# A change to a kernel

A Trainium2 kernel in raw Bass. Each change is traced through the code before it is run; then its result is given, and at the end why.

## The inputs

From the reference program:

~~~python
kernel_name = 'mk_gnn_ffn_d1_gnn_r64_a5ac6f'
~~~

The reference program's inputs, by name, type and shape:

~~~text
x: float32 [10000, 512]
src: int32 [2500]
dst: int32 [2500]
edge_attr_128: float32 [2500, 128]
L0_gnn_W1: float32 [512, 640]
L0_gnn_b1: float32 [512]
L0_gnn_W2: float32 [512, 512]
L0_gnn_b2: float32 [512]
L0_gnn_W_ih: float32 [1536, 512]
L0_gnn_W_hh: float32 [1536, 512]
L0_gnn_b_ih: float32 [1536]
L0_gnn_b_hh: float32 [1536]
L0_gnn_gamma: float32 [512]
L0_gnn_beta: float32 [512]
L0_gnn_run_mean: float32 [512]
L0_gnn_run_var: float32 [512]
L0_ffn_Wg: float32 [512, 8]
L0_ffn_bg: float32 [8]
L0_ffn_W1: float32 [8, 512, 32]
L0_ffn_b1: float32 [8, 32]
L0_ffn_W2: float32 [8, 32, 512]
L0_ffn_b2: float32 [8, 512]
L0_ffn_Ws1: float32 [512, 32]
L0_ffn_bs1: float32 [32]
L0_ffn_Ws2: float32 [32, 512]
L0_ffn_bs2: float32 [512]
~~~

## The kernel

This version passes the check below. Parts that the changes do not touch are left out, as marked.

~~~python
import concourse.bass as bass
from concourse import mybir
F32 = mybir.dt.float32
F32R = mybir.dt.float32r
I32 = mybir.dt.int32
U32 = mybir.dt.uint32
ALU = mybir.AluOpType
ACT = mybir.ActivationFunctionType
# ... lines 9 to 16 stand in the diff
    E = R * EC
# ... lines 18 to 26 stand in the diff
    V = HS + NE + 1
    SUP = 4
    NSUP = EC // SUP
# ... lines 30 to 36 stand in the diff
    assert SUP % GS == 0
    cursor = [(nc.sbuf_base + 63) // 64 * 64]
    def place(name, shape, dt=F32):
        size = 4
        for n in shape[1:]:
            size *= n
        at = cursor[0]
        cursor[0] = (at + size + 31) // 32 * 32
        return nc.alloc_sbuf_tensor_at(name, list(shape), dt, offset=at)
# ... lines 46 to 50 left out
        at = cursor[0] - (size + 31) // 32 * 32
# ... lines 52 to 63 left out
    f1_lo, f1_raw = place_low("f1_lo", [P, DK, F1])
    region_f2 = cursor[0]
    f2_hi = place("f2_hi", [P, KF, D], F32R)
    f2_lo, f2_raw = place_low("f2_lo", [P, KF - 1, D])
    region_a = cursor[0]
    whh_hi = place("whh_hi", [P, DK, G3], F32R)
    whh_lo, whh_raw = place_low("whh_lo", [P, DK, G3])
    region_b = cursor[0]
    bank = [nc.alloc_psum_tensor(f"bank{k}", [P, 512], F32) for k in range(8)]
    def sem(name):
        return nc.alloc_semaphore(name)
    def wait_from(eng, s, n):
        if not isinstance(n, int) or n > 0:
            eng.wait_ge(s, n)
    held = {e: sem(f"held_{e}") for e in ("pool", "dve")}
    cursor[0] = region_f
    same = place("same", [R, SUP, SW], F32R)
    paired = place("paired", [R, GE, 8, 8])
    group_paired = place("group_paired", [R, NSUP, SUP, SUP])
    assert cursor[0] <= region_f2
    cursor[0] = region_f2
    msg_hi = place("msg_hi", [R, SUP, D], F32R)
    assert cursor[0] <= region_a
    cursor[0] = region_a
# ... lines 88 to 91 left out
    xs = place("xs", [R, SUP, D])
    row_i = place("row_i", [R, SW], I32)
    b2_row = place("b2_row", [R, D])
    assert cursor[0] <= region_b
# ... lines 96 to 101 stand in the diff
    a_lo = place("a_lo", [P, DK, SW], F32R)
    region_g = cursor[0]
    g_out = place("g_out", [R, GS, G3])
    region_bias = cursor[0]
    ig_bias = place("ig_bias", [R, G3])
    src_i = place("src_i", [R, EC], I32)
# ... lines 108 to 113 stand in the diff
    node_init = place("node_init", [R, NT], I32)
# ... lines 115 to 117 left out
    nm_e = place("nm_e", [R, SUP])
# ... lines 119 to 139 stand in the diff
    region_e = cursor[0]
    m_hi = place("m_hi", [P, K1, SW], F32R)
    m_lo, m_raw = place_low("m_lo", [P, K1, SW])
    r_hi = place("r_hi", [P, DK, SW], F32R)
# ... lines 144 to 151 stand in the diff
    b2_in = sem("b2_in")
    dst_in = sem("dst_in")
    consts = sem("consts")
    iotas = sem("iotas")
# ... lines 156 to 163 left out
    f1_in = sem("f1_in")
    f2_in = sem("f2_in")
    f2_set = sem("f2_set")
# ... lines 167 to 172 left out
    whh_hi_done = sem("whh_hi_done")
    whh_lo_done = sem("whh_lo_done")
# ... lines 175 to 179 left out
    row_in = sem("row_in")
    dst_f_done = sem("dst_f_done")
    table_init = sem("table_init")
    xs_in = [sem(f"xs_in{j}") for j in range(SUP)]
# ... lines 184 to 189 left out
    t_e = sem("t_e")
# ... lines 191 to 202 left out
    same_done = sem("same_done")
    agg = sem("agg")
    a_hi_done = sem("a_hi_done")
# ... lines 206 to 213 stand in the diff
    all_dst_in = sem("all_dst_in")
# ... lines 215 to 221 stand in the diff
    table_in = sem("table_in")
    w1v = w1t.rearrange("(k p) n -> p k n", p=P)
# ... lines 224 to 242 stand in the diff
    assert FIRST % UNROLL == 0
    cursor[0] = region_e
    slot_at = place("slot_at", [R, 2], I32)
# ... lines 246 to 254 left out
    neg_mean = {k: place(f"neg_mean{k}", [R, 1]) for k in (1, 2)}
# ... lines 256 to 261 stand in the diff
    hn_raw = place("hn_raw", [R, 2, D])
# ... lines 263 to 279 left out
    hid = place("hid", [R, 2, KF * P])
    extra = place("extra", [R, V])
# ... lines 282 to 294 left out
    hid_set = sem("hid_set")
# ... lines 296 to 357 left out
        def first(self, k):
            return isinstance(self.i, int) and self.t + k == 0
# ... lines 360 to 397 left out
    def turn(pe, to, rows_of, chunks):
        for k in range(chunks):
            last = pe.transpose(to[:, k * R:(k + 1) * R], rows_of[:, k * P:(k + 1) * P], ident[0:R, 0:R])
        return last
    def turn_h(pe, p):
# ... lines 403 to 422 stand in the diff
            def attributes(g):
                wait_from(sp, l1, DK * g)
                sp.dma_start(m_raw[:, K1 - 1, :], attr_t[:, g * SW:(g + 1) * SW]).then_inc(attr_in, 16)
            def destinations(g):
                sp.wait_ge(same_done, SUP * g)
# ... lines 428 to 434 stand in the diff
            sp.dma_start(w1_raw[:, 3:K1, :], w1v[:, 3:K1, :]).then_inc(w1_in[1], 16)
            sp.wait_ge(xs_in[SUP - 1], 16)
# ... lines 437 to 444 stand in the diff
                sp.dma_start(bn_cols[:, n, :], of.rearrange("(p k) -> p k", p=P)).then_inc(bn_in, 16)
            for k in range(DK):
# ... lines 447 to 452 stand in the diff
            sp.dma_start(slot_of_node[0:N, :].rearrange("(p t) o -> p (t o)", t=NT), node_init[:, :])\
                .then_inc(table_init, 16)
            destinations(1)
            sp.wait_ge(bn_step, 5)
            sp.dma_start(bn_rows.rearrange("n (p k) -> p n k", p=P), bn_cols[:, 0:2, :]).then_inc(bn_out, 16)
# ... lines 458 to 465 stand in the diff
            for g in range(1, NSUP - 1):
# ... lines 467 to 473 left out
            sp.wait_ge(l2, EC)
            sp.wait_ge(msg_done, EC)
            for t in range(2):
                sp.dma_start(xt[:, t, :], x_tiles[:, t, :]).then_inc(x_in[t], 16)
            for k in range(DK):
                sp.dma_start(whh_raw[:, k, :], whhv[:, k, :]).then_inc(whh_in[k], 16)
# ... lines 480 to 490 stand in the diff
            for j in range(SUP):
                store(SUP * (NSUP - 1) + j)
# ... lines 493 to 505 stand in the diff
                pool.wait_ge(rs_ready, g + 1)
                pool.tensor_tensor(nmr_e[:, :], nm_e[:, :], rs_e[:, :], ALU.mult).then_inc(nmr_ready, 1)
            def enter(c):
# ... lines 509 to 519 stand in the diff
                               pattern=[[-1, P]], channel_multiplier=1).then_inc(consts, 1)
            pool.memset(minus_half[:, :], -0.5).then_inc(consts, 1)
            pool.iota(node_init[:, :], pattern=[[0, NT]], base=E, channel_multiplier=1).then_inc(iotas, 1)
            pool.iota(is_lo[:, :], pattern=[[0, 2]], base=0, channel_multiplier=1,
                      allow_small_or_imprecise_dtypes=True).then_inc(is_lo_step, 1)
# ... lines 525 to 546 stand in the diff
            pool.wait_ge(bn_step, 2)
            pool.tensor_tensor(bn_gamma, bn_gamma, bn_var, ALU.mult).then_inc(bn_step, 1)
            pool.wait_ge(bn_step, 3)
            pool.tensor_tensor(bn_mean, bn_mean, bn_gamma, ALU.mult).then_inc(bn_step, 1)
            pool.wait_ge(bn_step, 4)
            pool.tensor_tensor(bn_beta, bn_beta, bn_mean, ALU.subtract).then_inc(bn_step, 1)
            entered = 0
# ... lines 554 to 570 stand in the diff
                return act.activation(hi, raw, ACT.Copy)
            def normalise(g):
                act.wait_ge(nmr_ready, g + 1)
                for j in range(SUP):
                    act.activation(xs[:, j, :], xs[:, j, :], ACT.Identity, bias=nmr_e[:, j:j + 1],
# ... lines 576 to 645 left out
# ... lines 646 to 654 stand in the diff
            def lo_of(lo, raw, hi):
                return dve.tensor_tensor(lo, raw, hi.bitcast(F32), ALU.subtract)
            def stats(g):
                wait_from(dve, nmr_ready, g)
                for j in range(SUP):
                    dve.wait_ge(xs_in[j], 16 * (g + 1))
# ... lines 661 to 670 left out
            def transposed_lo(g, j):
                dve.wait_ge(t_hi, SUP * g + j + 1)
                dve.tensor_tensor(m_lo[:, 0:DK, j * R:(j + 1) * R],
                                  bank[2 + j % 2][:, 0:DK * R].rearrange("p (k r) -> p k r", k=DK),
                                  m_hi[:, 0:DK, j * R:(j + 1) * R].bitcast(F32), ALU.subtract).then_inc(t_lo, 1)
            def layer1(g, b):
                dve.wait_ge(r_hi_done, DK * g + b + 1)
                lo_of(r_lo[:, b, :], r_raw[:, b, :], r_hi[:, b, :]).then_inc(r_lo_done, 1)
            def compare(g):
                dve.wait_ge(row_in, 16 * (g + 1))
                wait_from(dve, agg, DK * g)
                for i in range(SUP):
                    dve.tensor_scalar(same[:, i, :], row_i[:, :], dst_f[:, SUP * g + i:SUP * g + i + 1], None,
                                      ALU.is_equal).then_inc(same_done, 1)
            def messages(g, j):
                dve.wait_ge(l2, SUP * g + j + 1)
                wait_from(dve, agg, DK * g)
# ... lines 688 to 698 left out
            def sums_lo(g):
                for f in range(DK):
                    dve.wait_ge(a_hi_done, DK * g + f + 1)
# ... lines 702 to 776 stand in the diff
# ... lines 777 to 781 left out
            lo_of(w2_lo[:, :, :], w2_raw[:, :, :], w2_hi[:, :, :]).then_inc(w2_lo_done, 1)
            dve.wait_ge(dst_in, 16)
# ... lines 784 to 795 stand in the diff
# ... lines 796 to 803 left out
            dve.tensor_tensor(ig_bias[:, 0:2 * D], ig_bias[:, 0:2 * D], ig_bhh[:, :], ALU.add).then_inc(bias_done, 1)
# ... lines 805 to 815 stand in the diff
                for b in range(DK):
                    layer1(g, b)
                    if g == 1:
# ... lines 819 to 824 stand in the diff
# ... lines 825 to 839 left out
            dve.tensor_scalar(is_lo[:, 0:1], is_lo[:, 0:1], float(2 * V), None, ALU.is_lt).then_inc(is_lo_step, 1)
            dve.wait_ge(is_lo_step, 3)
            dve.tensor_tensor(is_lo[:, 0:1], is_lo[:, 0:1], is_lo[:, 1:2], ALU.mult).then_inc(is_lo_step, 1)
            dve.wait_ge(is_lo_step, 4)
            dve.tensor_scalar(is_lo[:, 1:2], is_lo[:, 0:1], -1.0, 1.0, ALU.mult, ALU.add).then_inc(is_lo_step, 1)
# ... lines 845 to 877 stand in the diff
        @block.tensor
        def _(pe):
            def transposes(g, j):
                pe.wait_ge(h_e, SUP * g + j + 1)
                wait_from(pe, t_lo, SUP * g + j - 1)
                for k in range(DK):
                    last = pe.transpose(bank[2 + j % 2][:, k * R:(k + 1) * R], xs[:, j, k * P:(k + 1) * P],
# ... lines 885 to 921 left out
            def sums(g):
                pe.wait_ge(same_done, SUP * (g + 1))
                pe.wait_ge(msg_lo_done, SUP * (g + 1))
                for f in range(DK):
                    wait_from(pe, a_lo_done, DK * g + f - 1)
                    n = 0
                    for i in range(SUP):
                        for m in (msg_hi, msg_lo):
                            last = pe.matmul(bank[4 + f % 2][:, 0:SW], m[:, i, f * P:(f + 1) * P], same[:, i, :],
                                             start=n == 0, stop=n == 2 * SUP - 1)
                            n += 1
                    last.then_inc(agg, 1)
            def product(g, j):
                if j == 0:
# ... lines 936 to 943 stand in the diff
                            pe.wait_ge(wih_lo_done, k + 1)
                        for a, w in ((a_hi, wih_hi), (a_hi, wih_lo), (a_lo, wih_hi)):
                            last = pe.matmul(to[0:R, :], a[:, k, j * R:(j + 1) * R], w[:, k, q * D:(q + 1) * D],
# ... lines 947 to 971 left out
            for j in range(SUP - 1):
# ... lines 973 to 978 stand in the diff
        def _(sp):
            def store(t, s):
                at = t if isinstance(t, int) else sp.snap(t)
# ... lines 982 to 999 left out
        def _(pool):
            def gather(p, k):
                s, t = p.slot(k), p.t
                pool.tensor_copy(slot_at[:, s:s + 1], node_slot[:, bass.ds(t + k, 1)]).then_inc(slot_copied, 1)
                pool.wait_ge(slot_copied, t + k + 1).then_inc(held["pool"], 1)
                pool.indirect_dma_start(out=gates[:, s, :], out_offset=None, in_=gates_in,
                                        in_offset=bass.IndirectOffsetOnAxis(ap=slot_at[:, s:s + 1], axis=0),
                                        ).then_inc(gates_loaded[s], 16)
# ... lines 1008 to 1018 left out
            def body(p):
# ... lines 1020 to 1041 left out
                if p.has(2):
                    norm(p, 2, 1)
                    if p.has(0):
                        pool.wait_ge(n_pre_done, t + 1)
                        pool.wait_ge(r_pre_done, t + 1)
# ... lines 1047 to 1068 stand in the diff
            def body(p):
# ... lines 1070 to 1268 left out
def kernel(x, src, dst, edge_attr_128, L0_gnn_W1, L0_gnn_b1, L0_gnn_W2, L0_gnn_b2, L0_gnn_W_ih, L0_gnn_W_hh,
           L0_gnn_b_ih, L0_gnn_b_hh, L0_gnn_gamma, L0_gnn_beta, L0_gnn_run_mean, L0_gnn_run_var, L0_ffn_Wg,
           L0_ffn_bg, L0_ffn_W1, L0_ffn_b1, L0_ffn_W2, L0_ffn_b2, L0_ffn_Ws1, L0_ffn_bs1, L0_ffn_Ws2, L0_ffn_bs2):
    import numpy as np
    import concourse.bacc as bacc
    from concourse.bass_utils import run_bass_kernel_spmd
    rows, edge_tiles, sup = 125, 20, 4
# ... lines 1276 to 1291 stand in the diff
            for k, v in arrays.items()]
    out = nc.dram_tensor("out", tuple(np.asarray(x).shape), F32, kind="ExternalOutput").ap()
    gnn_ffn(nc, *args, out)
    result = run_bass_kernel_spmd(nc, [arrays], core_ids=[0])
    return result.results[0]["out"]
~~~

## The check

Each version is built for the chip and then run in the instruction-level simulator with its race detector on. The run must end, and the outputs must be finite and agree with the reference within bounds. A version can fail by a data race, a semaphore race, a deadlock, NaN or inf, wrong values, a read of memory that it has not written, or a refusal by the build. The simulator fills memory that was never written with NaN and refuses most reads of bytes that still belong to an earlier tile.

## Change 1, to the kernel above

~~~diff
--- before.py
+++ after.py
@@ -9,8 +9,8 @@
 AX_X = mybir.AxisListType.X
 P = 128
 EPS = 1e-5
-def gnn_ffn(nc, x, src, dst, dst_rows, attr_t, w1t, b1, w2t, b2, wih_t, whh_t, b_ih, b_hh, gamma, beta,
-            run_mean, run_var, wg, bg, ew1, eb1, ew2, eb2, ws1, bs1, ws2, bs2, out):
+def gnn_ffn(nc, x, src, dst, dst_rows, dst_back, attr_t, w1t, b1, w2t, b2, wih_t, whh_t, b_ih, b_hh, gamma, beta,
+            run_mean, run_var, f1w, bg, eb1, bs1, f2w, out):
     N, D = x.shape
     R, EC = src.shape
     NT = N // R
@@ -18,9 +18,7 @@
     DK = D // P
     K1 = w1t.shape[0] // P
     G3 = 3 * D
-    NE = wg.shape[1]
-    HE = ew1.shape[1]
-    HS = ws1.shape[1]
+    NE, HE, HS = bg.shape[0], eb1.shape[0], bs1.shape[0]
     HF = HE // NE
     F1 = NE + HE + HS
     KF = 3
@@ -30,7 +28,7 @@
     SW = SUP * R
     GE = (EC + 7) // 8
     assert N == R * NT and EC == SUP * NSUP and HE == (KF - 1) * P and 3 * V <= P and NT % 2 == 0
-    gates_in = nc.dram_tensor("gates_in", (E + R + SW, G3), F32, kind="Internal").ap()
+    gates_in = nc.dram_tensor("gates_in", (E + R, G3), F32, kind="Internal").ap()
     bn_rows = nc.dram_tensor("bn_rows", (2, D), F32, kind="Internal").ap()
     slot_of_node = nc.dram_tensor("slot_of_node", (N + E, 1), I32, kind="Internal").ap()
     GS = 2
@@ -96,6 +94,7 @@
     cursor[0] = region_b
     wih_hi = place("wih_hi", [P, DK, G3], F32R)
     wih_lo, wih_raw = place_low("wih_lo", [P, DK, G3])
+    region_msg = cursor[0]
     msg_lo, msg_raw = place_low("msg_lo", [R, SUP, D])
     region_ahi = cursor[0]
     a_hi = place("a_hi", [P, DK, SW], F32R)
@@ -108,6 +107,7 @@
     dst_i = place("dst_i", [R, EC], I32)
     dst_f = place("dst_f", [R, GE * 8])
     gval = place("gval", [R, NSUP, 8])
+    group_base = place("group_base", [R, NSUP, 8])
     bn_cols = place("bn_cols", [P, 4, DK])
     b1_col = place("b1_col", [P, DK])
     is_lo = place("is_lo", [P, 2])
@@ -119,21 +119,20 @@
     rs_e = place("rs_e", [R, SUP])
     nmr_e = place("nmr_e", [R, SUP])
     own_i = place("own_i", [R, EC], I32)
-    own_inv = place("own_inv", [R, EC])
-    own_group_inv = place("own_group_inv", [R, EC])
+    own_end = place("own_end", [R, EC])
     spare_row = place("spare_row", [R, EC])
     spare_node = place("spare_node", [R, EC])
     found = place("found", [R, GE * 8], U32)
     found_f = place("found_f", [R, GE * 8])
-    first_place = place("first_place", [R, GE * 8])
+    last_place = place("last_place", [R, GE * 8])
     group_found = place("group_found", [R, NSUP, 8], U32)
     group_found_f = place("group_found_f", [R, NSUP, 8])
     group_place = place("group_place", [R, EC])
-    is_first = place("is_first", [R, EC])
-    group_first = place("group_first", [R, EC])
+    is_last = place("is_last", [R, EC])
+    has_earlier = place("has_earlier", [R, EC])
     to_row = place("to_row", [R, EC])
     to_node = place("to_node", [R, EC])
-    add_at = place("add_at", [R, EC], I32)
+    carry_at = place("carry_at", [R, EC], I32)
     node_at = place("node_at", [R, EC], I32)
     f2_last = place("f2_last", [P, D])
     f2_last_hi = place("f2_last_hi", [P, D], F32R)
@@ -144,8 +143,8 @@
     r_lo, r_raw = place_low("r_lo", [P, DK, SW])
     assert cursor[0] <= nc.sbuf_usable_end, (cursor[0], nc.sbuf_usable_end)
     all_dst_i = nc.alloc_sbuf_tensor_at("all_dst_i", [R, E], I32, offset=region_g)
-    all_dst = nc.alloc_sbuf_tensor_at("all_dst", [R, E], F32, offset=region_g)
-    assert E <= GS * G3
+    all_dst = nc.alloc_sbuf_tensor_at("all_dst", [R, E + EC], F32, offset=region_g)
+    assert E + EC <= GS * G3
     ig_bhh = nc.alloc_sbuf_tensor_at("ig_bhh", [R, 2 * D], F32, offset=region_ahi)
     src_in = sem("src_in")
     b1_in = sem("b1_in")
@@ -206,8 +205,8 @@
     a_lo_done = sem("a_lo_done")
     g_prod = sem("g_prod")
     g_added = sem("g_added")
-    g_stored = [sem(f"g_stored{s}") for s in range(GS)]
-    g_entered = [sem(f"g_entered{s}") for s in range(GS)]
+    g_stored = [sem(f"g_stored{s}") for s in range(GS + 2)]
+    carried = [sem(f"carried{s}") for s in range(GS + 2)]
     bias_in = sem("bias_in")
     bias_done = sem("bias_done")
     bias_stored = sem("bias_stored")
@@ -215,7 +214,7 @@
     all_dst_done = sem("all_dst_done")
     place_step = sem("place_step")
     group_step = sem("group_step")
-    first_done = sem("first_done")
+    last_done = sem("last_done")
     targets = sem("targets")
     found_all = sem("found_all")
     scattered = sem("scattered")
@@ -224,19 +223,13 @@
     w2v = w2t.rearrange("(k p) n -> p k n", p=P)
     wihv = wih_t.rearrange("(k p) n -> p k n", p=P)
     whhv = whh_t.rearrange("(k p) n -> p k n", p=P)
-    ew1v = ew1.rearrange("(k p) n -> p k n", p=P)
-    ew2v = ew2.rearrange("(k p) n -> p k n", p=P)
-    wgv = wg.rearrange("(k p) n -> p k n", p=P)
-    ws1v = ws1.rearrange("(k p) n -> p k n", p=P)
+    f1v = f1w.rearrange("(k p) n -> p k n", p=P)
+    f2v = f2w.rearrange("(k p) n -> p k n", p=P)
     FW = KF - 1
     rows_of_biases = [
         (hn_bias[:, :], b_hh[2 * D:G3]),
         (f1_bias[:, 0:NE], bg), (f1_bias[:, NE:NE + HE], eb1), (f1_bias[:, NE + HE:F1], bs1),
     ]
-    f1_loads = [(f1_raw[:, :, 0:NE], wgv), (f1_raw[:, :, NE:NE + HE], ew1v), (f1_raw[:, :, NE + HE:F1], ws1v)]
-    f2_loads = [(f2_raw[:, :, :], ew2v)] + [
-        (f2_last[q * V + at:q * V + at + of.shape[0], :], of) for q in range(3)
-        for at, of in ((0, ws2), (HS, eb2), (HS + NE, bs2.rearrange("(o n) -> o n", o=1)))]
     def bcast(v):
         return v.rearrange("(o n) -> o n", o=1).broadcast_to((R, v.shape[0]))
     FIRST, UNROLL = 4, 4
@@ -256,6 +249,7 @@
     rstd = {k: place(f"rstd{k}", [R, 2]) for k in (1, 2)}
     shift = {k: place(f"shift{k}", [R, 2]) for k in (1, 2)}
     one_rstd = place("one_rstd", [R, 2])
+    late_out = [place("late_out0", [R, G3]), nc.alloc_sbuf_tensor_at("late_out1", [R, G3], F32, offset=region_msg)]
     assert cursor[0] <= region_e + 4 * (2 * K1 + 2 * DK) * SW
     cursor[0] = region_b
     gates = place("gates", [R, 2, G3])
@@ -403,20 +397,20 @@
         pe.wait_ge(h_done, p.t + 2)
         wait_from(pe, h_lo_done, p.t + 1)
         turn(pe, b_th, h[:, p.slot(1), :], DK).then_inc(h_turned, 1)
-    def add(pool, c):
-        g = c // SUP
-        if c % SUP == 0:
-            for s in range(GS):
-                pool.wait_ge(g_stored[s], 16 * SUP // GS * g)
-            if g == 1:
-                pool.wait_ge(bias_stored, 16 * (1 + SUP))
-            else:
-                for s in range(GS):
-                    pool.wait_ge(g_entered[s], 16 * SUP // GS * (g - 1))
-        pool.wait_ge(g_added, 3 * (c + 1)).then_inc(held["pool"], 1)
-        pool.indirect_dma_start(out=gates_in, in_=g_out[:, c % GS, :], in_offset=None,
-                                out_offset=bass.IndirectOffsetOnAxis(ap=add_at[:, c:c + 1], axis=0),
-                                compute_op=ALU.add).then_inc(g_entered[c % GS], 16)
+    LAST_BANKS = (1, 3, 4, 5, 6, 7)
+    def slot_of(c):
+        return c % GS if c < EC - SUP or c >= EC - 2 else c - (EC - SUP) + GS
+    def out_of(c):
+        s = slot_of(c)
+        return g_out[:, s, :] if s < GS else late_out[s - GS][:, :]
+    def carries(c):
+        return sum(slot_of(n) == slot_of(c) for n in range(SUP, c + 1))
+    def bank_of(c, q):
+        if c < EC - SUP:
+            return bank[6 + (3 * c + q) % 2]
+        return bank[LAST_BANKS[(3 * (c - EC + SUP) + q) % len(LAST_BANKS)]]
+    def banks_of(c):
+        return 2 if c < EC - SUP else len(LAST_BANKS)
     with nc.Block() as block:
         @block.sync
         def _(sp):
@@ -428,7 +422,7 @@
                 sp.dma_start(row_i[:, :], dst_rows[g:g + 1, :].broadcast_to((R, SW))).then_inc(row_in, 16)
             def store(c):
                 sp.wait_ge(g_added, 3 * (c + 1))
-                sp.dma_start(gates_in[c * R:(c + 1) * R, :], g_out[:, c % GS, :]).then_inc(g_stored[c % GS], 16)
+                sp.dma_start(gates_in[c * R:(c + 1) * R, :], out_of(c)).then_inc(g_stored[slot_of(c)], 16)
             sp.dma_start(src_i[:, :], src).then_inc(src_in, 16)
             sp.dma_start(w1_raw[:, 0:3, :], w1v[:, 0:3, :]).then_inc(w1_in[0], 16)
             sp.dma_start(m_raw[:, K1 - 1, :], attr_t[:, 0:SW]).then_inc(attr_in, 16)
@@ -437,8 +431,6 @@
             sp.dma_start(b1_col[:, :], b1).then_inc(b1_in, 16)
             sp.dma_start(dst_i[:, :], dst).then_inc(dst_in, 16)
             sp.dma_start(w2_raw[:, :, :], w2v).then_inc(w2_in, 16)
-            sp.dma_start(all_dst_i[:, :],
-                         dst_rows.rearrange("(o g) r -> o (g r)", o=1).broadcast_to((R, E))).then_inc(all_dst_in, 16)
             sp.dma_start(row_i[:, :], dst_rows[0:1, :].broadcast_to((R, SW))).then_inc(row_in, 16)
             sp.dma_start(b2_row[:, :], bcast(b2)).then_inc(b2_in, 16)
             for n, of in enumerate((gamma, beta, run_mean, run_var)):
@@ -447,6 +439,7 @@
                 if k == 2:
                     attributes(1)
                 sp.dma_start(wih_raw[:, k, :], wihv[:, k, :]).then_inc(wih_in[k], 16)
+            sp.dma_start(all_dst_i[:, :], dst_back.broadcast_to((R, E))).then_inc(all_dst_in, 16)
             sp.dma_start(ig_bias[:, :], bcast(b_ih)).then_inc(bias_in, 16)
             sp.dma_start(ig_bhh[:, :], bcast(b_hh[0:2 * D])).then_inc(bias_in, 16)
             sp.wait_ge(iotas, 1)
@@ -458,8 +451,7 @@
             for to, of in rows_of_biases:
                 sp.dma_start(to, bcast(of)).then_inc(bn_back, 16)
             sp.wait_ge(bias_done, 1)
-            for n in range(1 + SUP):
-                sp.dma_start(gates_in[E + n * R:E + (n + 1) * R, :], ig_bias[:, :]).then_inc(bias_stored, 16)
+            sp.dma_start(gates_in[E:E + R, :], ig_bias[:, :]).then_inc(bias_stored, 16)
             sp.wait_ge(bn_out, 16)
             for n, to in enumerate((bn_scale, bn_shift)):
                 sp.dma_start(to[:, :], bn_rows[n:n + 1, :].broadcast_to((R, D))).then_inc(bn_back, 16)
@@ -480,11 +472,9 @@
             for j in range(2, SUP):
                 store(SUP * (NSUP - 2) + j)
             sp.wait_ge(agg, EC)
-            for to, of in f1_loads:
-                sp.dma_start(to, of).then_inc(f1_in, 16)
-            sp.wait_ge(f2_set, 1)
-            for to, of in f2_loads:
-                sp.dma_start(to, of).then_inc(f2_in, 16)
+            sp.dma_start(f1_raw[:, :, :], f1v).then_inc(f1_in, 16)
+            sp.dma_start(f2_raw[:, :, :], f2v[:, 0:FW, :]).then_inc(f2_in, 16)
+            sp.dma_start(f2_last[:, :], f2v[:, FW, :]).then_inc(f2_in, 16)
             sp.wait_ge(scattered, 16 * EC)
             sp.dma_start(node_slot[:, :], slot_of_node[0:N, :].rearrange("(p t) o -> p (t o)", t=NT))\
                 .then_inc(table_in, 16)
@@ -493,13 +483,27 @@
             sp.wait_ge(bn_back, 16 * (2 + len(rows_of_biases)))
         @block.gpsimd
         def _(pool):
-            def gather_sources(g):
-                for j in range(SUP):
-                    pool.wait_ge(t_e, SUP * (g - 1) + j + 1).then_inc(held["pool"], 1)
-                    pool.indirect_dma_start(out=xs[:, j, :], out_offset=None, in_=x,
-                                            in_offset=bass.IndirectOffsetOnAxis(
-                                                ap=src_i[:, g * SUP + j:g * SUP + j + 1], axis=0),
-                                            ).then_inc(xs_in[j], 16)
+            def gather_source(g, j):
+                wait_from(pool, t_e, SUP * (g - 1) + j + 1)
+                pool.indirect_dma_start(out=xs[:, j, :], out_offset=None, in_=x,
+                                        in_offset=bass.IndirectOffsetOnAxis(
+                                            ap=src_i[:, g * SUP + j:g * SUP + j + 1], axis=0),
+                                        ).then_inc(xs_in[j], 16)
+            def carry(c):
+                g, s = c // SUP, slot_of(c)
+                if c % SUP == 0:
+                    for n in range(GS):
+                        pool.wait_ge(g_stored[n], 16 * SUP // GS * g)
+                    if g == 1:
+                        pool.wait_ge(targets, 2)
+                        pool.wait_ge(bias_stored, 16)
+                    if g == NSUP - 1:
+                        pool.wait_ge(agg, EC)
+                elif g < NSUP - 1 and c % SUP >= GS:
+                    pool.wait_ge(g_stored[s], 16 * (c // GS))
+                pool.indirect_dma_start(out=out_of(c), out_offset=None, in_=gates_in,
+                                        in_offset=bass.IndirectOffsetOnAxis(ap=carry_at[:, c:c + 1], axis=0),
+                                        ).then_inc(carried[s], 16)
             def front(g):
                 pool.wait_ge(var_e, g + 1)
                 pool.tensor_tensor(rs_e[:, :], ve_e[:, :], minus_half[0:R, :], ALU.pow).then_inc(rs_ready, 1)
@@ -509,11 +513,9 @@
                 pool.indirect_dma_start(out=slot_of_node, in_=own_i[:, c:c + 1], in_offset=None,
                                         out_offset=bass.IndirectOffsetOnAxis(ap=node_at[:, c:c + 1], axis=0),
                                         ).then_inc(scattered, 16)
-            pool.wait_ge(src_in, 16).then_inc(held["pool"], 1)
+            pool.wait_ge(src_in, 16)
             for j in range(SUP):
-                pool.indirect_dma_start(out=xs[:, j, :], out_offset=None, in_=x,
-                                        in_offset=bass.IndirectOffsetOnAxis(ap=src_i[:, j:j + 1], axis=0),
-                                        ).then_inc(xs_in[j], 16)
+                gather_source(0, j)
             pool.memset(ident[:, :], 0.0).then_inc(consts, 1)
             pool.wait_ge(consts, 1)
             pool.affine_select(out=ident[:, :], in_=ident[:, :], compare_op=ALU.not_equal, fill=1.0, base=0,
@@ -525,22 +527,22 @@
             pool.wait_ge(consts, 3)
             front(0)
             pool.iota(own_i[:, :], pattern=[[R, EC]], base=0, channel_multiplier=1).then_inc(iotas, 1)
-            pool.iota(own_inv[:, :], pattern=[[-R, EC]], base=E, channel_multiplier=-1,
+            pool.iota(own_end[:, :], pattern=[[R, EC]], base=1, channel_multiplier=1,
                       allow_small_or_imprecise_dtypes=True).then_inc(iotas, 1)
             pool.iota(spare_node[:, :], pattern=[[R, EC]], base=N, channel_multiplier=1,
                       allow_small_or_imprecise_dtypes=True).then_inc(iotas, 1)
-            for j in range(SUP):
-                at = slice(j, EC, SUP)
-                pool.iota(own_group_inv[:, at], pattern=[[0, NSUP]], base=SW - j * R, channel_multiplier=-1,
-                          allow_small_or_imprecise_dtypes=True).then_inc(iotas, 1)
-                pool.iota(spare_row[:, at], pattern=[[0, NSUP]], base=E + R + j * R, channel_multiplier=1,
-                          allow_small_or_imprecise_dtypes=True).then_inc(iotas, 1)
+            pool.iota(spare_row[:, :], pattern=[[0, EC]], base=E + 1, channel_multiplier=1,
+                      allow_small_or_imprecise_dtypes=True).then_inc(iotas, 1)
+            pool.iota(group_base[:, :, :], pattern=[[SW, NSUP], [0, 8]], base=0, channel_multiplier=0,
+                      allow_small_or_imprecise_dtypes=True).then_inc(iotas, 1)
             pool.iota(iota8[:, :], pattern=[[1, NE]], base=0, channel_multiplier=0,
                       allow_small_or_imprecise_dtypes=True).then_inc(iotas, 1)
             pool.memset(ones_col[:, :], 1.0).then_inc(iotas, 1)
-            gather_sources(1)
+            for j in range(SUP):
+                gather_source(1, j)
             front(1)
-            gather_sources(2)
+            for j in range(SUP):
+                gather_source(2, j)
             bn_gamma, bn_beta, bn_mean, bn_var = (bn_cols[:, n, :] for n in range(4))
             pool.wait_ge(bn_step, 1)
             pool.tensor_tensor(bn_var, bn_var, minus_half[:, :], ALU.pow).then_inc(bn_step, 1)
@@ -554,17 +556,21 @@
             for g in range(1, NSUP):
                 if g + 1 < NSUP:
                     front(g + 1)
-                for j in range(SUP):
-                    if g >= 2:
-                        add(pool, SUP * (g - 1) + j)
-                    if j == 1 and g + 2 < NSUP:
-                        gather_sources(g + 2)
+                for half in range(2):
+                    for j in range(2 * half, 2 * half + 2):
+                        if g >= 2:
+                            carry(SUP * (g - 1) + j)
+                    for j in range(2 * half, 2 * half + 2):
+                        if g + 2 < NSUP:
+                            gather_source(g + 2, j)
                 if g == 1:
                     pool.wait_ge(targets, 2)
-                    pool.wait_ge(table_init, 16).then_inc(held["pool"], 1)
+                    pool.wait_ge(table_init, 16)
                 while entered < min(EC, 7 * g):
                     enter(entered)
                     entered += 1
+            for j in range(SUP):
+                carry(EC - SUP + j)
         @block.scalar
         def _(act):
             def hi_of(hi, raw):
@@ -646,9 +652,9 @@
             for k in range(DK):
                 act.wait_ge(whh_in[k], 16)
                 hi_of(whh_hi[:, k, :], whh_raw[:, k, :]).then_inc(whh_hi_done, 1)
-            act.wait_ge(f1_in, 16 * len(f1_loads))
+            act.wait_ge(f1_in, 16)
             hi_of(f1_hi[:, :, :], f1_raw[:, :, :]).then_inc(f_hi_done, 1)
-            act.wait_ge(f2_in, 16 * len(f2_loads))
+            act.wait_ge(f2_in, 32)
             hi_of(f2_hi[:, 0:FW, :], f2_raw[:, :, :]).then_inc(f_hi_done, 1)
         @block.vector
         def _(dve):
@@ -702,75 +708,76 @@
                     dve.tensor_tensor(a_lo[:, f, :], bank[4 + f % 2][:, 0:SW], a_hi[:, f, :].bitcast(F32),
                                       ALU.subtract).then_inc(a_lo_done, 1)
             def take_gates(c, q):
-                if q == 0 and c >= GS:
+                at = slice(q * D, (q + 1) * D)
+                before = ig_bias[:, at]
+                if c >= SUP:
+                    before = out_of(c)[:, at]
+                    if q == 0:
+                        dve.wait_ge(carried[slot_of(c)], 16 * carries(c))
+                elif q == 0 and c >= GS:
                     dve.wait_ge(g_stored[c % GS], 16 * (c // GS))
-                    wait_from(dve, g_entered[c % GS], 16 * (c // GS - SUP // GS))
                 dve.wait_ge(g_prod, 3 * c + q + 1)
-                dve.scalar_tensor_tensor(g_out[:, c % GS, q * D:(q + 1) * D], ig_bias[:, q * D:(q + 1) * D],
-                                         is_first[:, c:c + 1], bank[6 + (3 * c + q) % 2][0:R, :],
-                                         ALU.mult, ALU.add).then_inc(g_added, 1)
+                dve.tensor_tensor(out_of(c)[:, at], bank_of(c, q)[0:R, :], before, ALU.add).then_inc(g_added, 1)
             def find(q):
-                dve.max_index(found[:, 8 * q:8 * q + 8], dst_f[:, 8 * q:8 * q + 8], all_dst[:, :])\
+                dve.max_index(found[:, 8 * q:8 * q + 8], dst_f[:, 8 * q:8 * q + 8], all_dst[:, 0:E])\
                     .then_inc(found_all, 1)
-            def find_in_group(g):
-                dve.max_index(group_found[:, g, :], gval[:, g, :], all_dst[:, g * SW:(g + 1) * SW])\
+            def find_before(g):
+                dve.max_index(group_found[:, g, :], gval[:, g, :], all_dst[:, E - g * SW:E + EC])\
                     .then_inc(found_all, 1)
-            def first_places():
-                dve.wait_ge(found_all, GE + NSUP)
+            def last_places():
+                dve.wait_ge(iotas, 8)
+                dve.wait_ge(found_all, GE + NSUP - 1)
                 dve.tensor_copy(found_f[:, :], found[:, :]).then_inc(place_step, 1)
-                dve.tensor_copy(group_found_f[:, :, :], group_found[:, :, :]).then_inc(group_step, 1)
+                dve.tensor_copy(group_found_f[:, 1:NSUP, :], group_found[:, 1:NSUP, :]).then_inc(group_step, 1)
                 eights = dst_f[:, :].rearrange("p (q i) -> p q i", i=8)
                 dve.tensor_tensor(paired[:, :, :, :], eights.unsqueeze(3).broadcast_to((R, GE, 8, 8)),
                                   eights.unsqueeze(2).broadcast_to((R, GE, 8, 8)), ALU.is_equal).then_inc(place_step, 1)
-                fours = gval[:, :, 0:SUP]
-                dve.tensor_tensor(group_paired[:, :, :, :], fours.unsqueeze(3).broadcast_to((R, NSUP, SUP, SUP)),
-                                  fours.unsqueeze(2).broadcast_to((R, NSUP, SUP, SUP)), ALU.is_equal)\
+                fours = gval[:, 1:NSUP, 0:SUP]
+                dve.tensor_tensor(group_paired[:, 1:NSUP, :, :],
+                                  fours.unsqueeze(3).broadcast_to((R, NSUP - 1, SUP, SUP)),
+                                  fours.unsqueeze(2).broadcast_to((R, NSUP - 1, SUP, SUP)), ALU.is_equal)\
                     .then_inc(group_step, 1)
                 dve.wait_ge(place_step, 2)
                 dve.tensor_scalar(found_f[:, :], found_f[:, :], -1.0, float(E), ALU.mult, ALU.add).then_inc(place_step, 1)
                 dve.wait_ge(group_step, 2)
-                dve.tensor_scalar(group_found_f[:, :, :], group_found_f[:, :, :], -1.0, float(SW), ALU.mult, ALU.add)\
-                    .then_inc(group_step, 1)
+                dve.tensor_tensor(group_found_f[:, 1:NSUP, :], group_base[:, 1:NSUP, :], group_found_f[:, 1:NSUP, :],
+                                  ALU.subtract).then_inc(group_step, 1)
                 dve.wait_ge(place_step, 3)
                 dve.tensor_tensor(paired[:, :, :, :], paired[:, :, :, :],
                                   found_f[:, :].rearrange("p (q i) -> p q i", i=8).unsqueeze(2)
                                   .broadcast_to((R, GE, 8, 8)), ALU.mult).then_inc(place_step, 1)
                 dve.wait_ge(group_step, 3)
-                dve.tensor_tensor(group_paired[:, :, :, :], group_paired[:, :, :, :],
-                                  group_found_f[:, :, 0:SUP].unsqueeze(2).broadcast_to((R, NSUP, SUP, SUP)), ALU.mult)\
-                    .then_inc(group_step, 1)
+                dve.tensor_tensor(group_paired[:, 1:NSUP, :, :], group_paired[:, 1:NSUP, :, :],
+                                  group_found_f[:, 1:NSUP, 0:SUP].unsqueeze(2).broadcast_to((R, NSUP - 1, SUP, SUP)),
+                                  ALU.mult).then_inc(group_step, 1)
                 dve.wait_ge(place_step, 4)
-                dve.tensor_reduce(first_place[:, :].rearrange("p (q i) -> p q i", i=8), paired[:, :, :, :], AX_X, ALU.max)\
+                dve.tensor_reduce(last_place[:, :].rearrange("p (q i) -> p q i", i=8), paired[:, :, :, :], AX_X, ALU.max)\
                     .then_inc(place_step, 1)
                 dve.wait_ge(group_step, 4)
-                dve.tensor_reduce(group_place[:, :].rearrange("p (g i) -> p g i", i=SUP), group_paired[:, :, :, :], AX_X,
-                                  ALU.max).then_inc(group_step, 1)
-                dve.wait_ge(iotas, 12)
+                dve.tensor_reduce(group_place[:, SUP:EC].rearrange("p (g i) -> p g i", i=SUP),
+                                  group_paired[:, 1:NSUP, :, :], AX_X, ALU.max).then_inc(group_step, 1)
                 dve.wait_ge(place_step, 5)
-                dve.tensor_tensor(is_first[:, :], first_place[:, 0:EC], own_inv[:, :], ALU.is_equal).then_inc(first_done, 1)
-                dve.tensor_scalar(to_row[:, :], first_place[:, 0:EC], -1.0, float(E), ALU.mult, ALU.add)\
-                    .then_inc(place_step, 1)
+                dve.tensor_tensor(is_last[:, :], last_place[:, 0:EC], own_end[:, :], ALU.is_equal).then_inc(last_done, 1)
+                dve.tensor_tensor(to_node[:, :], dst_f[:, 0:EC], spare_node[:, :], ALU.subtract).then_inc(last_done, 1)
                 dve.wait_ge(group_step, 5)
-                dve.tensor_tensor(group_first[:, :], group_place[:, :], own_group_inv[:, :], ALU.is_equal)\
+                dve.tensor_scalar(has_earlier[:, SUP:EC], group_place[:, SUP:EC], 0.0, None, ALU.is_gt)\
                     .then_inc(group_step, 1)
-                dve.tensor_tensor(to_node[:, :], dst_f[:, 0:EC], spare_node[:, :], ALU.subtract).then_inc(first_done, 1)
-                dve.wait_ge(place_step, 6)
-                dve.tensor_tensor(to_row[:, :], to_row[:, :], spare_row[:, :], ALU.subtract).then_inc(place_step, 1)
-                dve.wait_ge(group_step, 6)
-                dve.wait_ge(first_done, 2)
-                dve.tensor_tensor(group_first[:, :], group_first[:, :], is_first[:, :], ALU.subtract)\
+                dve.tensor_tensor(to_row[:, SUP:EC], group_place[:, SUP:EC], spare_row[:, SUP:EC], ALU.subtract)\
                     .then_inc(group_step, 1)
-                dve.tensor_tensor(to_node[:, :], to_node[:, :], is_first[:, :], ALU.mult).then_inc(first_done, 1)
+                dve.wait_ge(last_done, 2)
+                dve.tensor_tensor(to_node[:, :], to_node[:, :], is_last[:, :], ALU.mult).then_inc(last_done, 1)
                 dve.wait_ge(group_step, 7)
-                dve.wait_ge(place_step, 7)
-                dve.tensor_tensor(to_row[:, :], to_row[:, :], group_first[:, :], ALU.mult).then_inc(place_step, 1)
-                dve.wait_ge(first_done, 3)
+                dve.tensor_tensor(to_row[:, SUP:EC], to_row[:, SUP:EC], has_earlier[:, SUP:EC], ALU.mult)\
+                    .then_inc(group_step, 1)
+                dve.wait_ge(last_done, 3)
                 dve.tensor_tensor(node_at[:, :], to_node[:, :], spare_node[:, :], ALU.add).then_inc(targets, 1)
-                dve.wait_ge(place_step, 8)
-                dve.tensor_tensor(add_at[:, :], to_row[:, :], spare_row[:, :], ALU.add).then_inc(targets, 1)
+                dve.wait_ge(group_step, 8)
+                dve.tensor_tensor(to_row[:, SUP:EC], to_row[:, SUP:EC], spare_row[:, SUP:EC], ALU.add)\
+                    .then_inc(group_step, 1)
+                dve.wait_ge(group_step, 9)
+                dve.tensor_scalar(carry_at[:, SUP:EC], to_row[:, SUP:EC], -1.0, None, ALU.add).then_inc(targets, 1)
             dve.memset(dst_f[:, :], -1.0).then_inc(dst_f_done, 1)
             dve.memset(gval[:, :, :], -1.0).then_inc(dst_f_done, 1)
-            dve.memset(f2_last[:, :], 0.0).then_inc(f2_set, 1)
             for n, at in enumerate((slice(0, 3), slice(3, K1))):
                 dve.wait_ge(w1_hi_done, n + 1)
                 lo_of(w1_lo[:, at, :], w1_raw[:, at, :], w1_hi[:, at, :]).then_inc(w1_lo_done, 1)
@@ -784,12 +791,7 @@
             dve.wait_ge(dst_f_done, 2)
             dve.tensor_copy(dst_f[:, 0:EC], dst_i[:, :]).then_inc(dst_f_done, 1)
             dve.tensor_copy(gval[:, :, 0:SUP], dst_i[:, :].rearrange("p (g j) -> p g j", j=SUP)).then_inc(dst_f_done, 1)
-            dve.wait_ge(all_dst_in, 16)
-            dve.tensor_copy(all_dst[:, :], all_dst_i[:, :]).then_inc(all_dst_done, 1)
             layer1(0, 0)
-            dve.wait_ge(dst_f_done, 4)
-            dve.wait_ge(all_dst_done, 1).then_inc(held["dve"], 1)
-            find(0)
             layer1(0, 1)
             layer1(0, 2)
             layer1(0, 3)
@@ -805,11 +807,6 @@
             dve.wait_ge(bn_in, 64)
             dve.tensor_scalar(bn_cols[:, 3, :], bn_cols[:, 3, :], EPS, None, ALU.add).then_inc(bn_step, 1)
             sums_lo(0)
-            find(1)
-            find(2)
-            for g in range(NSUP):
-                find_in_group(g)
-            first_places()
             for g in range(1, NSUP):
                 if g + 1 < NSUP:
                     stats(g + 1)
@@ -819,6 +816,17 @@
                         dve.wait_ge(wih_hi_done, b + 1)
                         lo_of(wih_lo[:, b, :], wih_raw[:, b, :], wih_hi[:, b, :]).then_inc(wih_lo_done, 1)
                 compare(g)
+                if g == 1:
+                    dve.wait_ge(all_dst_in, 16)
+                    dve.wait_ge(dst_f_done, 4)
+                    dve.tensor_copy(all_dst[:, 0:E], all_dst_i[:, :]).then_inc(all_dst_done, 1)
+                    dve.tensor_copy(all_dst[:, E:E + EC], dst_f[:, 0:EC]).then_inc(all_dst_done, 1)
+                    dve.wait_ge(all_dst_done, 2).then_inc(held["dve"], 1)
+                    for q in range(GE):
+                        find(q)
+                    for n in range(1, NSUP):
+                        find_before(n)
+                    last_places()
                 for q in range(3):
                     take_gates(SUP * (g - 1), q)
                 if g + 1 < NSUP:
@@ -845,33 +853,31 @@
             dve.wait_ge(is_lo_step, 5)
             first_norm(dve, Period(0, -FIRST - 2))
             first_norm(dve, Period(0, -FIRST - 1))
-            last = SUP * (NSUP - 1)
+            for k in range(DK):
+                dve.wait_ge(whh_hi_done, k + 1)
+                lo_of(whh_lo[:, k, :], whh_raw[:, k, :], whh_hi[:, k, :]).then_inc(whh_lo_done, 1)
+            last = EC - SUP
             for q in range(3):
                 take_gates(last, q)
-                dve.wait_ge(whh_hi_done, q + 1)
-                lo_of(whh_lo[:, q, :], whh_raw[:, q, :], whh_hi[:, q, :]).then_inc(whh_lo_done, 1)
-            take_gates(last + 1, 0)
-            dve.wait_ge(whh_hi_done, DK)
-            lo_of(whh_lo[:, DK - 1, :], whh_raw[:, DK - 1, :], whh_hi[:, DK - 1, :]).then_inc(whh_lo_done, 1)
-            take_gates(last + 1, 1)
             dve.wait_ge(f_hi_done, 1)
             lo_of(f1_lo[:, :, :], f1_raw[:, :, :], f1_hi[:, :, :]).then_inc(f_lo_done, 1)
-            take_gates(last + 1, 2)
-            take_gates(last + 2, 0)
+            for q in range(3):
+                take_gates(last + 1, q)
             dve.wait_ge(f_hi_done, 2)
             lo_of(f2_lo[:, :, :], f2_raw[:, :, :], f2_hi[:, 0:FW, :]).then_inc(f_lo_done, 1)
-            take_gates(last + 2, 1)
-            dve.wait_ge(f2_in, 16 * len(f2_loads))
+            for q in range(2):
+                take_gates(last + 2, q)
+            dve.wait_ge(f2_in, 32)
             dve.tensor_copy(f2_last_hi[:, :], f2_last[:, :]).then_inc(f2_step, 1)
             dve.wait_ge(f2_step, 1)
             dve.tensor_tensor(f2_last[:, :], f2_last[:, :], f2_last_hi[:, :].bitcast(F32), ALU.subtract)\
                 .then_inc(f2_step, 1)
             dve.wait_ge(f2_step, 2)
             dve.tensor_scalar(f2_last[:, :], f2_last[:, :], is_lo[:, 0:1], None, ALU.mult).then_inc(f2_step, 1)
-            take_gates(last + 2, 2)
             dve.wait_ge(f2_step, 3)
             dve.scalar_tensor_tensor(f2_hi[:, FW, :], f2_last_hi[:, :].bitcast(F32), is_lo[:, 1:2], f2_last[:, :],
                                      ALU.mult, ALU.add).then_inc(f_lo_done, 1)
+            take_gates(last + 2, 2)
             h_low(dve, Period(0, -FIRST - 1))
             for q in range(3):
                 take_gates(last + 3, q)
@@ -936,8 +942,8 @@
                     pe.wait_ge(a_lo_done, DK * (g + 1))
                 c = SUP * g + j
                 for q in range(3):
-                    wait_from(pe, g_added, 3 * c + q - 1)
-                    to = bank[6 + (3 * c + q) % 2]
+                    wait_from(pe, g_added, 3 * c + q + 1 - banks_of(c))
+                    to = bank_of(c, q)
                     n = 0
                     for k in range(DK):
                         if c == 0 and q == 0:
@@ -973,6 +979,7 @@
                 product(NSUP - 1, j)
             turn_h(pe, Period(0, -FIRST - 1))
             product(NSUP - 1, SUP - 1)
+            pe.wait_ge(g_added, 3 * EC - 3)
             pe.wait_ge(whh_lo_done, DK)
             pe.wait_ge(f_lo_done, 3)
         @block.sync
@@ -1047,22 +1054,21 @@
                         pool.wait_ge(z_pre_done, t + 1).then_inc(held["pool"], 1)
                     if not p.early(2):
                         gather(p, 2)
-                    if p.first(1):
-                        for j in range(SUP):
-                            add(pool, EC - SUP + j)
-                        for s in range(GS):
-                            pool.wait_ge(g_stored[s], 16 * (EC // GS))
-                            pool.wait_ge(g_entered[s], 16 * ((EC - SUP) // GS))
-                        for s in range(2):
-                            pool.memset(hid[:, s, HE + 3 * V:KF * P], 0.0).then_inc(hid_set, 1)
-                        pool.memset(extra[:, V - 1:V], 0.5).then_inc(hid_set, 1)
-                        pool.wait_ge(table_in, 16)
-                        gather(p, 1)
-                        gather(p, 2)
                     s = p.slot(2)
                     pool.wait_ge(x_h_done, t + 3)
                     wait_from(pool, x1_done, t + 1)
                     pool.tensor_tensor(x_h_b[:, s, :], x_h[:, s, :], bn_shift[:, :], ALU.add).then_inc(x_h_b_done, 1)
+                if p.first(1):
+                    for s in range(GS):
+                        pool.wait_ge(g_stored[s], 16 * (EC - 2) // GS)
+                    for s in range(GS, GS + 2):
+                        pool.wait_ge(g_stored[s], 16)
+                    for s in range(2):
+                        pool.memset(hid[:, s, HE + 3 * V:KF * P], 0.0).then_inc(hid_set, 1)
+                    pool.memset(extra[:, V - 1:V], 0.5).then_inc(hid_set, 1)
+                    pool.wait_ge(table_in, 16)
+                    gather(p, 1)
+                    gather(p, 2)
             periods(pool, body)
         @block.scalar
         def _(act):
@@ -1276,16 +1282,19 @@
     src, dst, attr = np.asarray(src), np.asarray(dst), np.asarray(edge_attr_128)
     w1, w2 = np.asarray(L0_ffn_W1), np.asarray(L0_ffn_W2)
     by_row = dst.reshape(rows, edge_tiles)
+    last = [np.asarray(L0_ffn_Ws2), np.asarray(L0_ffn_b2), np.asarray(L0_ffn_bs2).reshape(1, -1)]
+    lasts = sum(v.shape[0] for v in last)
     arrays = dict(
         x=x, src=src.reshape(rows, edge_tiles), dst=by_row,
-        dst_rows=by_row.T.reshape(edge_tiles // sup, sup * rows),
+        dst_rows=by_row.T.reshape(edge_tiles // sup, sup * rows), dst_back=by_row.T.reshape(1, -1)[:, ::-1],
         attr_t=attr.reshape(rows, edge_tiles, -1).transpose(2, 1, 0).reshape(attr.shape[1], -1),
         w1t=np.asarray(L0_gnn_W1).T, b1=np.asarray(L0_gnn_b1).reshape(-1, 128).T, w2t=np.asarray(L0_gnn_W2).T, b2=L0_gnn_b2,
         wih_t=np.asarray(L0_gnn_W_ih).T, whh_t=np.asarray(L0_gnn_W_hh).T, b_ih=L0_gnn_b_ih, b_hh=L0_gnn_b_hh,
         gamma=L0_gnn_gamma, beta=L0_gnn_beta, run_mean=L0_gnn_run_mean, run_var=L0_gnn_run_var,
-        wg=L0_ffn_Wg, bg=L0_ffn_bg, ew1=w1.transpose(1, 0, 2).reshape(w1.shape[1], -1),
-        eb1=np.asarray(L0_ffn_b1).reshape(-1), ew2=w2.reshape(-1, w2.shape[2]), eb2=L0_ffn_b2,
-        ws1=L0_ffn_Ws1, bs1=L0_ffn_bs1, ws2=L0_ffn_Ws2, bs2=L0_ffn_bs2)
+        f1w=np.concatenate([np.asarray(L0_ffn_Wg), w1.transpose(1, 0, 2).reshape(w1.shape[1], -1),
+                            np.asarray(L0_ffn_Ws1)], axis=1),
+        bg=L0_ffn_bg, eb1=np.asarray(L0_ffn_b1).reshape(-1), bs1=L0_ffn_bs1,
+        f2w=np.concatenate([w2.reshape(-1, w2.shape[2])] + 3 * last + [np.zeros((128 - 3 * lasts, w2.shape[2]), w2.dtype)]))
     arrays = {f"in_{k}": np.ascontiguousarray(v) for k, v in arrays.items()}
     nc = bacc.Bacc("TRN2", target_bir_lowering=False, num_devices=1)
     args = [nc.dram_tensor(k, v.shape, mybir.dt.from_np(v.dtype), kind="ExternalInput").ap()
~~~

### Trace

**Step 1. The hunks in order.**
- Signature and host: packed `f1w` and `f2w`, new `dst_back`; NE, HE, HS now come from bias shapes.
- `gates_in` shrinks to E+R rows.
- New names: `region_msg`, `group_base`, `own_end`, `last_place`, `is_last`, `has_earlier`, `carry_at`, and `late_out` (two buffers).
- `all_dst` widens to E+EC. `g_stored` grows to four semaphores, and `carried` (four) replaces `g_entered`.
- The accumulating scatter `add` becomes a gather `carry`. `slot_of`, `out_of`, `bank_of`, `banks_of` choose slots and banks.
- SP: `all_dst_i` is loaded after wih, one bias store remains, f1/f2 loads are merged, and the `f2_set` wait goes.
- Pool: `gather_source`, `carry`, new iotas, and some `held` increments dropped.
- DVE: `take_gates` adds the carried row, the finds move into g == 1, and the tail is reordered.
- PE: six banks for the last group and a wait for `g_added` 57. The second-phase Pool block `p.first(1)` moves.

Numbers: R=125, EC=20, SUP=4, NSUP=5, SW=500, E=2500, D=512, G3=1536, GE=3, GS=2.

**Step 2. Does the recurrence give the same sums?** `same` compares a group's 500 destinations with each tile, so each edge's product covers all the group's messages to its destination. `carry(c)` fetches a row of the latest earlier group with that destination, or a bias row. Adding the product gives bias plus prefix sum, and the node table points at the last edge. The sum is complete, provided the indices are right.

**Step 3. Indices.** `dst_back` reverses positions: index r is position 2499-r. `found_f * -1 + E` gives position+1, and `own_end` is R*c+p+1, so `is_last` matches. `find_before(g)` searches columns E-500g to E+20. A hit at f < 500g has position 500g-1-f, and `group_base - found` is position+1. A hit among the 20 appended own destinations gives zero or less, so `is_gt` 0.0 gives 0. For duplicates among a row's four, successive matches may differ, but `group_paired` with max takes the largest place, and the appended columns hold enough copies. Without an earlier edge, `to_row` becomes `spare_row` = E+1+p; minus 1 it is E+p, at most 2624, the last row of `gates_in`. The pads of -1 only meet unequal entries or unread columns. The real edges' positions, rows and node numbers are exact in fp32.

**Step 4. Counts in `last_places`.** `found_all`: 3 + 4 = 7, waited as `GE + NSUP - 1`. `iotas`: node_init, own_i, own_end, spare_node, spare_row, group_base, iota8, ones_col make 8, the number waited. `place_step` reaches 5; `group_step` goes copy 1, pair 2, subtract 3, multiply 4, reduce 5, then 6 and 7, multiply 8, add 9; `last_done` reaches 3; `targets` 2. Every read waits for its producer, which the Trainium skill on VectorE asks for even on one engine. Whether an omitted line waits `iotas` above 8 cannot be seen.

**Step 5. `all_dst` in region_g.** Bytes: 2520*4 = 10080 of 12288. The int-to-float copy is exactly in place. `wait_ge(all_dst_done, 2)` covers both copies. Columns E to E+EC are written from `dst_f` after `dst_f_done` 4. The first `take_gates` overwrites the region after `last_places`, which waited for all finds. Columns 0:SUP of `carry_at`, `to_row` and `has_earlier` stay unwritten, and `carry` starts at c=4.

**Step 6. Slots and semaphores.** c=4: Pool waits `g_stored[0]` and `[1]` ≥ 32, that is stores 0 to 3, then `targets` 2 and `bias_stored` 16. DVE waits `carried[0]` 16. c=6: `g_stored[0]` ≥ 48, stores 0, 2, 4; `carries(6)` = 2, wait 32. c=14: ≥ 112, seven stores. c=16: both ≥ 128, and `agg` 20; slot 2, wait 16. c=17: slot 3. c=18: slot 0, free because 128 counted store 14; `carries` counts 4, 6, 8, 10, 12, 14, 18 = 7, wait 112. Could two DMAs fill one count? Each slot's next carry waits for the previous store, and that store waits for the add which consumed the previous carry. One is in flight per semaphore.

**Step 7. DRAM races.** `carry(7)` may run beside `store(6)`. It reads rows of groups before its own, all counted at c%4 == 0, or bias rows. The rows are disjoint. Indirect access with nearby plain stores also existed under `add`, which likewise named the whole tensor.

**Step 8. `late_out`.** `late_out1` takes 6144 of `msg_lo`'s 8192 bytes. Its last readers are the matmuls of `sums(4)`, and `carry(16)` waits `agg` 20. `late_out0` lies over r buffers, whose uses precede l2 and hence agg. Neighbours placed in omitted lines use other addresses of that cursor. Second-phase buffers from `region_b` may reach `region_msg`; `gates` is guarded by the four `g_stored` waits (144, 144, 16, 16: nine stores per old slot, one per new). The remaining layout, and the total behind `assert cursor[0] <= region_e + ...`, are left out.

**Step 9. PSUM.** Group 4 indices 48 to 59 use banks 1,3,4,5,6,7 twice. Index 52 on bank 6 waits `g_added` 47, exactly past index 46, the last on bank 6. Index 53 on bank 7 waits 48, past 47. Index 54 on bank 1 waits 49. Banks 4 and 5: `a_lo_done` 20 precedes `product(4,0)`, so ACT and DVE have read them. Banks 1 and 3 served earlier layers whose readers finished before the matmuls of `sums(4)`. After the products, `wait_ge(g_added, 57)` leaves only 5, 6, 7 pending. Which bank the second phase touches first is in omitted lines. `take_gates` reads one PSUM operand, legal for VectorE.

**Step 10. Deadlock?** `take_gates(6)` needs `carry(6)`, behind `gather_source(4,0)` and `(4,1)`, which wait `t_e` 13 and 14. These transposes need DVE work of group 2 and early group 3, not take 6, unless PE issues c=6 fully before `transposes(3,1)`; that order is not printed. `carry(14)` needs store 12; stores 14 and 15 stand after SP's l2 wait, so 12 and 13 stand before it. `carry(16)` needs stores 14 and 15, which precede SP's agg wait, and no SP line before them needs c=16. DVE waits for all four whh parts before c=16; PE can run six products ahead, and the passing order already had those parts before `take_gates(17,1)`. `scattered` reaches 320 with 7, 14, 20 entries.

**Step 11. f1, f2 and the rest.** `f2w` has 256 + 3V + zeros = 384 rows, so `f2_last` is fully written by DMA and the removed memset is not missed. Its row order Ws2, b2, bs2 repeats at q*V. Two loads make 32, both waits say 32; f1 one load, 16. The loads stand after `agg` EC, past msg_hi, same and paired. The dropped `held` increments only sat on waits that remain. In `p.first(1)`, the `x_h_b` add now precedes the block; it waits `x_h_done` 2, for two tiles that the prologue normalises without gates.

**Step 12. Forecast.** No fault was followed to its end. The riskiest new access is the carry gather into reused `g_out` and `late_out`, closed by `pool.wait_ge(g_stored[s], 16 * (c // GS))` and `pool.wait_ge(agg, EC)`. What remains is unseen: issue order on PE, the second phase's banks and layout, and the space assertion. A pass is expected.

Verdict before the run: it passes the check (chance of passing: 72 in 100).

### Result

The version failed with a data race.

~~~text
RaceCondition: Single-core race (core 0)
READ(dst_f_91) without proper synchronization with prior op WRITE(dst_f_91) which is DVE instruction #21, but this READ is only synchronized with DVE instructions through #19.
Prior Instruction I-914 : DVE TensorCopy wait:S[dst_f_done]>=2 out=[dt.float32@dst_f_91_set:[[24, 125], [1, 20]]] in=[dt.int32@dst_i_90_set:[[20, 125], [1, 20]]]  update:S[dst_f_done]++1
Current Instruction I-925 : DVE TensorScalarPtr wait:S[row_in]>=16 out=[dt.float32r@same_67_set:[[2000, 125], [1, 500]]] in=[dt.int32@row_i_78_set:[[500, 125], [1, 500]], dt.float32@dst_f_91_set:[[24, 125], [1, 1]]] op0=AluOpType.is_equal reverse0=False op1=AluOpType.bypass reverse1=False apply_transpose=False is_tensor_scalar_addr=False is_scalar_tensor_tensor=False is_tensor_tensor_scan=False negate_second_output=False  update:S[same_done]++1
~~~

## Trying a fix

The message names two DVE instructions: I-914 is `dve.tensor_copy(dst_f[:, 0:EC], dst_i[:, :])`, DVE #21, and I-925 is the `ALU.is_equal` of `compare(0)`, which takes `dst_f[:, 0:1]` as its per-partition scalar. The 2 of `dst_f_done` belongs to I-914 and covers only the two memsets. I-925 waits for `row_in` 16, which SP's load raises. The old order had `dve.wait_ge(dst_f_done, 4)` before `find(0)`, hence before `compare(0)`. The change moved both into `if g == 1:`, after `compare(0)` and `compare(1)`, so DVE is known complete only through #19. A repair has to wait for the copy, which raises the count to 3, before the first compare. The old place after `layer1(0, 0)` serves every later reader; 4 also covers `gval`. No other printed reader of `dst_f` or `gval` comes earlier.

~~~diff
--- before.py
+++ after.py
@@ -793,4 +793,5 @@
             dve.tensor_copy(gval[:, :, 0:SUP], dst_i[:, :].rearrange("p (g j) -> p g j", j=SUP)).then_inc(dst_f_done, 1)
             layer1(0, 0)
+            dve.wait_ge(dst_f_done, 4)
             layer1(0, 1)
             layer1(0, 2)
~~~

Two memsets and two copies, all earlier in DVE's own order, raise `dst_f_done` to 4, so the wait cannot deadlock and orders I-914 before every `compare`. No count or space total changes. The later wait in `if g == 1:` stays and holds at once. The risk is a second fault behind this one: another DVE read that leaned on the moved waits, or the unseen bank order, the left-out `iotas` total or the overlay of `late_out`. A pass is somewhat more likely than not. Chance of passing: 70 in 100.

The patched version passed the check.

The run confirms that the wait closes the race and that no second fault stops the check; it was not run on a chip. The patch cures the fault and gives up no part of the change. The `dst_f_done` wait under `if g == 1:` is now redundant. The wait could also stand directly after the two copies. The forecast's "left-out `iotas` total" is false: the printed lines add up to 8, and only a left-out waiter would be unseen.

## Why change 1 failed

The deciding rule comes from the Trainium skill's VectorE page: program order on one engine does not order a read after a write. Before the change, a wait placed for the finds also protected `compare`, which has no wait of its own for its scalar.

On a chip, harm is unlikely (not run). The same page measured that one intervening DVE op removes the stale read, and the `gval` copy and the `layer1` calls lie between. The page still measured other shapes than this one.

The trace in hindsight. No step visited `compare(0)`. Step 1 noted "the finds move into g == 1" but not that a wait moved with them. Step 5 met `dst_f_done` 4 and used it only for the copy into `all_dst`. Step 4's "Every read waits for its producer" holds inside `last_places`, yet another reader of `dst_f`, printed in full in `compare`, was never tried against it. Listing the readers of `dst_f` between the old place of the wait and the new one would have shown the gap.

Step 7 also rested partly on `add` having named the whole tensor, which is no proof for a gather. Step 11's "The dropped `held` increments only sat on waits that remain" is false for one of them: `pool.wait_ge(g_added, 3 * (c + 1)).then_inc(held["pool"], 1)` in `add` went together with its wait. The message does not concern it, and the patched version passed without it. Step 12's "What remains is unseen" is false as well: its list leaves out this gap, to which printed lines point. The call of `compare(0)` itself is left out, but the printed `sums_lo(0)` before the loop needs the sums that wait for its `same_done` counts, so it has to come before the moved wait.

To carry over. When a change moves a block together with a semaphore wait, list every later reader of the awaited buffer that relied on that wait, and check that each one between the old place and the new is still ordered after the producer, by a wait of its own, by an earlier one or, for a producer on the same engine, by an explicit drain. A same-engine producer does not excuse it.
